# A change to a kernel

A Trainium2 kernel in raw Bass. Each change is traced through the code before it is run; then its result is given, and at the end why.

## The inputs

From the reference program:

~~~python
kernel_name = 'mk_gnn_resnorm_d4_gnn_r32_71d8be'
~~~

The reference program's inputs, by name, type and shape:

~~~text
x: float32 [3125, 128]
src: int32 [53125]
dst: int32 [53125]
edge_attr_128: float32 [53125, 128]
edge_type_4: int32 [53125]
L2_gnn_W: float32 [4, 128, 128]
L2_gnn_att_vectors: float32 [5, 4, 64]
L2_gnn_confounder_probs: float32 [5]
L2_gnn_edge_importance: float32 [4]
L2_gnn_bias: float32 [128]
L3_gnn_W1: float32 [256, 128]
L3_gnn_b1: float32 [128]
L3_gnn_W2: float32 [128, 128]
L3_gnn_b2: float32 [128]
~~~

## The kernel

This version passes the check below. Parts that the changes do not touch are left out, as marked.

~~~python
from contextlib import ExitStack
import concourse.bass as bass
from concourse import mybir
F32 = mybir.dt.float32
BF16 = mybir.dt.bfloat16
I32 = mybir.dt.int32
ALU = mybir.AluOpType
ACT = mybir.ActivationFunctionType
AX = mybir.AxisListType
P = 128
LN_EPS = 1e-5
MOB_EPS = 1e-7
NEG = -1e30
G = 5
RB = 4
# ... lines 16 to 22 stand in the diff
    def __init__(self, eng, sem):
        self.eng, self.sem, self.n, self.seen = eng, sem, 0, 0
    def restart(self):
        self.eng.sem_clear(self.sem)
        self.n = self.seen = 0
    def go(self, ins):
        self.n += 1
        ins.then_inc(self.sem, 1)
        return self.n
    def link(self, ins):
        self.need(self.go(ins))
    def need(self, n):
        if n > self.seen:
            self.eng.wait_ge(self.sem, n)
            self.seen = n
def build_program(nc, x, src, dst, edge_attr, edge_type, W2n, att, conf, importance, bias2,
                  W1m, b1m, W2m, b2m, out):
    N, D = x.shape
    E = src.shape[0]
    NTILE = -(-N // P)
    NP = NTILE * P
    NGRP = NTILE // G
    T, H, K = W2n.shape[0], att.shape[1], att.shape[0]
    C = D // H
    HK = H * K
    LD = E // 125
    assert NTILE % G == 0 and E % 125 == 0 and D == P and NP > N and LD % HIST_COLS == 0
    NCHUNK = LD // HIST_COLS
# ... lines 51 to 57 stand in the diff
        return nc.dram_tensor(name, shape, dt, kind="Internal").ap()
    node_tab = dram("node_tab", [NP, 4], I32)
    h_tab = [dram(f"h_tab{i}", [NP, D]) for i in range(3)]
    m_tab = dram("m_tab", [NP, MW])
    t_tab = dram("t_tab", [NP, T * TW])
    src_pad = dram("src_pad", [E + W], I32)
    type_pad = dram("type_pad", [E + W], I32)
    unit_hi = [sum(-(-d // RB) + 1 for d in deg_max[:g]) for g in range(NGRP + 1)]
    NLIST = max(unit_hi[g] + NWIN[g] * UPW for g in range(NGRP)) + 1
    slot_node = dram("slot_node", [NLIST, P, SLOTS], I32)
    slot_typed = dram("slot_typed", [NLIST, P, SLOTS], I32)
    def flat(ap):
        names = "abcd"[:len(ap.shape)]
        ap = ap.rearrange(" ".join(names) + " -> (" + " ".join(names) + ")") if len(ap.shape) > 1 else ap
        return ap.rearrange("(n o) -> n o", o=1)
    ctx = ExitStack()
    with ctx:
        made = {}
        def unique(name):
            made[name] = made.get(name, 0) + 1
            return name if made[name] == 1 else f"{name}_{made[name]}"
        def sb(name, shape, dt=F32, c=ctx):
            return c.enter_context(nc.sbuf_tensor(unique(name), shape, dt))
        def psum(name, shape, c):
            return c.enter_context(nc.psum_tensor(unique(name), shape, F32))
        def sem(name, c):
            return c.enter_context(nc.semaphore(unique(name)))
# ... lines 85 to 90 stand in the diff
        real = sb("real", [P, NTILE])
        ctl = sb("ctl", [1, 64], I32)
        ident = sb("ident", [P, P])
# ... lines 94 to 100 stand in the diff
            return bounds(eng, UB, NGRP + 1, list(range(NGRP + 1)), unit_hi)
        with ExitStack() as c0:
            cnt = sb("cnt", [P, NTILE], F32, c0)
            low = sb("low", [P, P], F32, c0)
            high = sb("high", [P, P], F32, c0)
            ones = sb("ones", [P, P], F32, c0)
            nodeid = sb("nodeid", [P, NTILE], I32, c0)
            dsts = sb("dsts", [125, LD], I32, c0)
            dlo = sb("dlo", [125, LD], I32, c0)
            dhi = sb("dhi", [125, LD], I32, c0)
# ... lines 111 to 113 left out
            zi = sb("zi", [1, W], I32, c0)
            with ExitStack() as c1, nc.Block() as block:
                masked, filled, loaded, copied, split, cleared = (
                    sem(n, c1) for n in ("masked", "filled", "loaded", "copied", "split", "cleared"))
                @block.gpsimd
                def _(pool):
                    pool.memset(ident[:], 0.0).then_inc(filled, 1)
# ... lines 121 to 123 left out
                    pool.affine_select(out=ident[:], in_=ident[:], compare_op=ALU.not_equal, fill=1.0, base=0,
                                       pattern=[[-1, P]], channel_multiplier=1).then_inc(masked, 1)
                    pool.affine_select(out=low[:], in_=low[:], compare_op=ALU.is_gt, fill=0.0, base=0,
                                       pattern=[[-1, P]], channel_multiplier=1).then_inc(masked, 1)
                    pool.affine_select(out=high[:], in_=high[:], compare_op=ALU.is_gt, fill=0.0, base=0,
                                       pattern=[[1, P]], channel_multiplier=-1).then_inc(masked, 1)
                    pool.iota(nodeid[:], pattern=[[P, NTILE]], base=0, channel_multiplier=1).then_inc(masked, 1)
                    pool.iota(iota_w[:], pattern=[[1, W]], base=0, channel_multiplier=0,
                              allow_small_or_imprecise_dtypes=True).then_inc(masked, 1)
                    pool.iota(iol[:], pattern=[[1, P]], base=0, channel_multiplier=0,
                              allow_small_or_imprecise_dtypes=True).then_inc(masked, 1)
                @block.sync
                def _(sp):
                    sp.dma_start(dsts[:], dst.rearrange("(p n) -> p n", p=125)).then_inc(loaded, 16)
                    sp.dma_start(src_pad[0:E].rearrange("(p n) -> p n", p=125),
                                 src.rearrange("(p n) -> p n", p=125)).then_inc(copied, 16)
                    sp.dma_start(type_pad[0:E].rearrange("(p n) -> p n", p=125),
                                 edge_type.rearrange("(p n) -> p n", p=125)).then_inc(copied, 16)
                    sp.dma_start(h_tab[0][0:N, :], x).then_inc(copied, 16)
                    sp.wait_ge(cleared, 2)
                    sp.dma_start(src_pad[E:E + W].rearrange("(o n) -> o n", o=1), zi[:]).then_inc(copied, 16)
                    sp.dma_start(type_pad[E:E + W].rearrange("(o n) -> o n", o=1), zi[:]).then_inc(copied, 16)
                    sp.dma_start(h_tab[0][N:NP, :], zeros[0:NP - N, 0:D]).then_inc(copied, 16)
                    sp.wait_ge(copied, 96)
                @block.vector
                def _(dve):
                    dve.memset(zeros[:], 0.0).then_inc(cleared, 1)
                    dve.memset(zi[:], 0).then_inc(cleared, 1)
                    dve.memset(ones[:], 1.0).then_inc(split, 1)
                    dve.wait_ge(loaded, 16)
                    dve.tensor_scalar(dlo[:], dsts[:], P - 1, None, ALU.bitwise_and).then_inc(split, 1)
                    dve.tensor_scalar(dhi[:], dsts[:], 7, None, ALU.arith_shift_right).then_inc(split, 1)
                    dve.wait_ge(split, 3)
                    dve.tensor_copy(dlof[:], dlo[:]).then_inc(split, 1)
                    dve.tensor_copy(dhif[:], dhi[:]).then_inc(split, 1)
            with ExitStack() as c1:
# ... lines 160 to 163 left out
                zeroed = sem("zeroed", c1)
                hot = [sem(f"hot{i}", c1) for i in range(2)]
                hot_used = [sem(f"hot_used{i}", c1) for i in range(2)]
                counted, degrees = sem("counted", c1), sem("degrees", c1)
# ... lines 168 to 172 left out
                with nc.Block() as block:
# ... lines 174 to 194 left out
                    def _(pe):
                        def products(b):
                            for j in range(HIST_COLS):
                                mm = pe.matmul(count_ps[:, 0:NTILE], hlo[b][:, j, :], hhi[b][:, j, :],
# ... lines 199 to 203 left out
                        pe.matmul(count_ps[:, :], zb[:], zeros[:].bitcast(BF16)[:, 0:512], start=True, stop=False,
                                  skip_group_check=True)
# ... lines 206 to 211 left out
            with ExitStack() as c1:
# ... lines 213 to 217 left out
                onesc = sb("onesc", [P, NTILE], F32, c1)
# ... lines 219 to 223 left out
                cf = sb("cf", [1, 64], F32, c1)
                ci = sb("ci", [1, 64], I32, c1)
                row_ps = psum("row_ps", [P, 7 * 512], c1)
                pre_ps = psum("pre_ps", [P, 512], c1)
                diag_made, row_made, row_kept, prefixed, ordered, placed, read_back, own = (
                    sem(n, c1) for n in ("diag_made", "row_made", "row_kept", "prefixed", "ordered",
                                         "placed", "read_back", "own"))
                with nc.Block() as block:
                    @block.tensor
                    def _(pe):
                        pe.matmul(pre_ps[:, 0:NTILE], high[:], cnt[:], start=True, stop=True)
                        pe.matmul(pre_ps[:, 32:32 + NTILE], ones[:], cnt[:], start=True, stop=True).then_inc(prefixed, 1)
                        pe.wait_ge(diag_made, 1)
                        df = diag[:].rearrange("p t j -> p (t j)")
                        for b in range(-(-NP // 512)):
                            e = min(NP, 512 * b + 512)
                            mm = pe.matmul(row_ps[:, 512 * b:e], ones[:], df[:, 512 * b:e], start=True, stop=True)
                            mm.then_inc(row_made, 1)
                    @block.scalar
                    def _(act):
                        for b in range(-(-NP // 512)):
                            e = min(NP, 512 * b + 512)
                            act.wait_ge(row_made, b + 1)
                            act.activation(drow[:, 512 * b:e], row_ps[:, 512 * b:e], ACT.Copy).then_inc(row_kept, 1)
                    @block.vector
                    def _(dve):
                        s = Steps(dve, own)
                        dve.tensor_tensor(diag[:], ident[:].unsqueeze(1).to_broadcast([P, NTILE, P]),
                                          cnt[:].unsqueeze(2).to_broadcast([P, NTILE, P]), ALU.mult).then_inc(diag_made, 1)
# ... lines 253 to 260 left out
                        for t in range(NTILE):
# ... lines 262 to 269 left out
                            s.go(dve.scalar_tensor_tensor(out=diag[:, 0, :], in0=mine, scalar=deg, in1=low[:],
                                                          op0=ALU.is_ge, op1=ALU.mult, accum_out=part[:, 2, t:t + 1]))
# ... lines 272 to 281 left out
                        dve.sem_inc(ordered, 1)
                        dve.wait_ge(read_back, 16)
                        s.link(dve.tensor_copy(nodef[:], node[:]))
                        s.link(dve.tensor_scalar(rdeg[:], nodef[:, :, 1], 1.0, None, ALU.max))
# ... lines 286 to 292 stand in the diff
                            s.link(dve.tensor_scalar(raw, raw, span.bit_length() - 1, None, ALU.arith_shift_right))
# ... lines 294 to 304 stand in the diff
                    @block.gpsimd
                    def _(pool):
                        pool.wait_ge(ordered, 1)
                        for t in range(NTILE):
                            pool.indirect_dma_start(node_tab, bass.IndirectOffsetOnAxis(ap=pos[:, t:t + 1], axis=0),
                                                    rec[:, t, :], None).then_inc(placed, 16)
                    @block.sync
                    def _(sp):
                        sp.wait_ge(placed, 16 * NTILE)
                        sp.dma_start(node[:], node_tab.rearrange("(t p) c -> p t c", p=P)).then_inc(read_back, 16)
                        sp.wait_ge(read_back, 16)
        with ExitStack() as c1:
            offi = sb("offi", [P, G], I32, c1)
            off = sb("off", [P, G], F32, c1)
            wsrc = sb("wsrc", [P, G, W], I32, c1)
            wtyp = sb("wtyp", [P, G, W], I32, c1)
            end = sb("end", [P, NTILE], F32, c1)
            start_of = sb("start_of", [P, NTILE], F32, c1)
            val = sb("val", [P, G, W], F32, c1)
# ... lines 324 to 327 left out
            offsets, windows, listed, written, list_free, own, gone, features, marker = (
                sem(n, c1) for n in ("offsets", "windows", "listed", "written", "list_free", "own", "gone",
                                     "features", "marker"))
            with nc.Block() as block:
                def each_turn(eng, body):
                    wn = bounds(eng, WB, NGRP, [1] * NGRP, NWIN)
                    ub = unit_bounds(eng)
# ... lines 335 to 341 left out
                def _(pool):
                    for t in range(NTILE):
                        pool.indirect_dma_start(X[:, t, :], None, h_tab[0],
                                                bass.IndirectOffsetOnAxis(ap=node[:, t, 2:3], axis=0)).then_inc(features, 16)
                    def body(g, w, turn, u0):
                        pool.wait_ge(offsets, turn + 1)
                        pool.sem_inc(marker, 1)
                        for k in range(G):
                            pool.indirect_dma_start(wsrc[:, k, :], None, flat(src_pad),
                                                    bass.IndirectOffsetOnAxis(ap=offi[:, k:k + 1], axis=0)).then_inc(windows, 16)
                            pool.indirect_dma_start(wtyp[:, k, :], None, flat(type_pad),
                                                    bass.IndirectOffsetOnAxis(ap=offi[:, k:k + 1], axis=0)).then_inc(windows, 16)
# ... lines 354 to 356 left out
                def _(dve):
                    s = Steps(dve, own)
                    dve.tensor_tensor(end[:], nodef[:, :, 0], nodef[:, :, 1], ALU.add).then_inc(gone, 1)
                    dve.wait_ge(gone, 1)
                    def body(g, w, turn, u0):
                        s.restart()
                        cols = slice(g * G, (g + 1) * G)
                        s.link(dve.tensor_scalar(off[:], start_of[:, cols], float(E), None, ALU.min))
                        dve.tensor_copy(offi[:], off[:]).then_inc(offsets, 1)
# ... lines 366 to 382 left out
                    dve.tensor_copy(start_of[:], nodef[:, :, 0]).then_inc(gone, 1)
# ... lines 384 to 386 left out
                def _(sp):
# ... lines 388 to 403 left out
                    sp.sem_inc(marker, 1)
# ... lines 405 to 419 left out
        def gather_unit(pool, u, table, slot, rows, slots_in, rows_in, rows_free, marker):
            for q in range(RB):
                pool.wait_ge(slots_in[q], 16 * u + 16)
                pool.wait_ge(rows_free[q], u + 1)
                pool.sem_inc(marker, 1)
# ... lines 425 to 440 left out
                    def _(sp):
                        for one in (*pass_sems[0], *pass_sems[1], pass_marker):
                            sp.sem_clear(one)
# ... lines 444 to 451 left out
        def add_rows(pe, acc, rows, start=False):
            pe.matmul(acc[:, 0:4 * P].rearrange("p (k d) -> p k d", k=4), ident[:], rows[:, 0:4, 0:D],
                      start=start, stop=False, skip_group_check=True)
            return pe.matmul(acc[:, 4 * P:5 * P], ident[:], rows[:, 4, 0:D], start=start, stop=False,
                             skip_group_check=True)
        def clear_sums(pe, acc):
            pe.matmul(acc[:, 0:4 * P], ident[:], zeros[:], start=True, stop=False, skip_group_check=True)
            pe.matmul(acc[:, 4 * P:5 * P], ident[:], zeros[:, 0:P], start=True, stop=False, skip_group_check=True)
        def cols(g):
            return slice(g * G, (g + 1) * G)
        def wide(ap, n=D):
            return ap.unsqueeze(2).to_broadcast([P, G, n])
# ... lines 464 to 477 left out
        for layer in range(3):
            with ExitStack() as c1:
                rows, slot, slots_in, rows_in, rows_free, marker = pass_memory(c1, D)
                acc = psum("acc", [P, 2, 1024], c1)
                own, summed, stored = sem("own", c1), sem("summed", c1), sem("stored", c1)
                with nc.Block() as block:
                    @block.sync
                    def _(sp):
                        load_slots(sp, slot_node, slot, slots_in, rows_in)
                    @block.gpsimd
                    def _(pool):
                        ub = unit_bounds(pool)
                        def store(g):
                            pool.wait_ge(summed, g + 1)
# ... lines 492 to 501 left out
                    def _(pe):
                        ub = unit_bounds(pe)
                        for q in range(RB):
                            pe.sem_inc(rows_free[q], 1)
                        for g in range(NGRP):
                            if g >= 2:
                                pe.wait_ge(summed, g - 1)
                            clear_sums(pe, acc[:, g % 2, :])
                            with pe.Fori(ub[g], ub[g + 1]) as u:
                                for q in range(RB):
                                    pe.wait_ge(rows_in[q], (16 * G) * u + 16 * G)
                                    add_rows(pe, acc[:, g % 2, :], rows[q]).then_inc(rows_free[q], 1)
                    @block.vector
                    def _(dve):
                        ub = unit_bounds(dve)
                        s = Steps(dve, own)
                        for g in range(NGRP):
                            if layer == 0:
                                s.link(dve.tensor_scalar(RES[:, cols(g), :], X[:, cols(g), :], 2.0, None, ALU.mult))
                            dve.wait_ge(rows_free[RB - 1], ub[g + 1] + 1)
# ... lines 522 to 527 left out
                            dve.sem_inc(summed, 1)
# ... lines 529 to 534 left out
        with ExitStack() as c1:
# ... lines 536 to 538 left out
            own, std_in, std_out, staged = (sem(n, c1) for n in ("own", "std_in", "std_out", "staged"))
            stored = [sem(f"stored{i}", c1) for i in range(2)]
# ... lines 541 to 561 left out
                def _(act):
                    for g in range(NGRP):
                        roots(act, st, std_in, std_out, g)
                @block.gpsimd
                def _(pool):
                    for g in range(NGRP):
                        pool.wait_ge(staged, g + 1)
                        scatter_group(pool, g, m_tab, lambda t: stage[g % 2][:, t - g * G, :], stored[g % 2])
                    pool.wait_ge(stored[0], 16 * G * ((NGRP + 1) // 2))
                    pool.wait_ge(stored[1], 16 * G * (NGRP // 2))
        with ExitStack() as c1:
            gam = sb("gam", [P, NTILE], F32, c1)
            with ExitStack() as c2:
                rows, slot, slots_in, rows_in, rows_free, marker = pass_memory(c2, MW)
                junk = sb("junk", [P, 2 * G, D], F32, c2)
                us = sb("us", [P, G, D], F32, c2)
                gp = sb("gp", [P, NGRP, 2, G], F32, c2)
                o2 = sb("o2", [P, NGRP, G], F32, c2)
                two = lambda name, n: [sb(f"{name}{i}", [P, n, G], F32, c2) for i in range(2)]
                sdd, den, nn, mix, mm = two("sdd", 3), two("den", 2), two("nn", 2), two("mix", 3), two("mm", 4)
                tmp, one = two("tmp", 4), two("one", 2)
                s3 = sb("s3", [P, 3, G], F32, c2)
                p3 = sb("p3", [P, 3, G], F32, c2)
                quad = sb("quad", [P, 4, G], F32, c2)
                ab = sb("ab", [P, 2, G], F32, c2)
                nb = sb("nb", [P, 2, G], F32, c2)
                bab = sb("bab", [P, 2, G], F32, c2)
                dn = sb("dn", [P, G], F32, c2)
                z4 = sb("z4", [P, 4, G], F32, c2)
                z2 = sb("z2", [P, 2, G], F32, c2)
# ... lines 592 to 597 stand in the diff
                        load_slots(sp, slot_node, slot, slots_in, rows_in)
                    @block.gpsimd
                    def _(pool):
                        ub = unit_bounds(pool)
# ... lines 602 to 607 stand in the diff
                        for g in range(NGRP):
                            with act.Fori(ub[g], ub[g + 1]) as u:
                                for q in range(RB):
                                    act.wait_ge(scale_in, u * RB + (q + 1))
                                    for k in range(G):
# ... lines 613 to 618 stand in the diff
                        s = Steps(dve, own)
# ... lines 620 to 625 stand in the diff
                        def each(ap, n):
                            return ap.unsqueeze(1).to_broadcast([P, n, G])
                        def message(g, u, q):
                            R, c, i = rows[q], cols(g), q % 2
                            s2, valid = R[:, :, D], R[:, :, D + 1]
                            sd, dot, dd = sdd[i], sdd[i][:, 1, :], d2[:, c]
                            dve.wait_ge(rows_in[q], (16 * G) * u + 16 * G)
                            for k in range(G):
                                d = s.go(dve.tensor_tensor_reduce(junk[:, k, :], R[:, k, 0:D], X[:, g * G + k, :], 1.0, 0.0,
                                                                  ALU.mult, ALU.add, sdd[i][:, 1, k:k + 1]))
                                yield
# ... lines 637 to 679 left out
                        def add_message(g, u, q, side):
# ... lines 681 to 726 left out
                            next(side, None)
# ... lines 728 to 730 left out
                            next(side, None)
                            s.need(t)
                            t = s.go(TT(S2, z2[:, 0, :], z2[:, 1, :], ALU.add))
                            next(side, None)
                            dve.wait_ge(scaled, u * RB + (q + 1))
                            for k in range(G):
                                t = s.go(STT(out=O[:, g * G + k, :], in0=R[:, k, 0:D], scalar=bab[:, 0, k:k + 1],
                                             in1=us[:, k, :], op0=ALU.mult, op1=ALU.add))
                                next(side, None)
                            s.need(t)
# ... lines 741 to 751 stand in the diff
                                    add_message(g, u, q, side)
                        s.restart()
                        s.link(dve.tensor_copy(gam[:].rearrange("p (g k) -> p g k", g=NGRP), gp[:, :, 0, :]))
            with ExitStack() as c2:
                junk = sb("junk", [P, NTILE, D], F32, c2)
                st = sb("st", [P, 4, G], F32, c2)
                sq = sb("sq", [P, G, D], F32, c2)
                names = "n2 xo nrm nc lp lm z th f ok y2 xy den c1 c2 t".split()
                v = {n: sb("w_" + n, [P, NTILE], F32, c2) for n in names}
                V = {n: v[n][:] for n in names}
                own, roots_in, roots_out, std_in, std_out = (
                    sem(n, c2) for n in ("own", "roots_in", "roots_out", "std_in", "std_out"))
                with nc.Block() as block:
                    @block.scalar
                    def _(act):
                        act.wait_ge(roots_in, 1)
                        act.activation(V["nrm"], V["n2"], ACT.Sqrt).then_inc(roots_out, 1)
                        act.wait_ge(roots_in, 2)
                        act.activation(V["lp"], V["lp"], ACT.Ln).then_inc(roots_out, 1)
                        act.activation(V["lm"], V["lm"], ACT.Ln).then_inc(roots_out, 1)
                        act.wait_ge(roots_in, 3)
                        act.activation(V["th"], V["z"], ACT.Tanh).then_inc(roots_out, 1)
                        for g in range(NGRP):
                            roots(act, st, std_in, std_out, g)
                    @block.vector
                    def _(dve):
                        s = Steps(dve, own)
                        TT, TS, STT = dve.tensor_tensor, dve.tensor_scalar, dve.scalar_tensor_tensor
# ... lines 780 to 836 left out
        with ExitStack() as c1:
# ... lines 838 to 842 left out
            cf = sb("cf", [P, K], F32, c1)
# ... lines 844 to 850 left out
            loaded, zeroed, own, turned, kept, vecs, vkept, exp_in, exp_out, staged = (
                sem(n, c1) for n in ("loaded", "zeroed", "own", "turned", "kept", "vecs", "vkept", "exp_in",
                                     "exp_out", "staged"))
            x_turned, x_kept, multiplied = (sem(n, c1) for n in ("x_turned", "x_kept", "multiplied"))
            stored = [sem(f"stored{i}", c1) for i in range(2)]
            with nc.Block() as block:
                @block.sync
                def _(sp):
                    sp.dma_start(Wt[:], W2n.rearrange("t i o -> i t o")).then_inc(loaded, 16)
                    sp.dma_start(cf[:], conf.rearrange("(o k) -> o k", o=1).to_broadcast([P, K])).then_inc(loaded, 16)
                    sp.dma_start(imp[:], importance.rearrange("(o k) -> o k", o=1).to_broadcast([P, T])).then_inc(loaded, 16)
                    sp.dma_start(bias[:], bias2.rearrange("(o k) -> o k", o=1).to_broadcast([P, D])).then_inc(loaded, 16)
# ... lines 863 to 893 left out
                def _(act):
                    act.wait_ge(exp_in, 1)
                    act.activation(cf[:], cf[:], ACT.Exp, accum_out=cs[:, 1:2]).then_inc(exp_out, 1)
                    for t in range(NTILE):
                        act.wait_ge(x_turned, t + 1)
                        if t >= 2:
                            act.wait_ge(multiplied, t - 1)
                        act.activation(xT[t % 2][:], turn_ps[:, t % 2, 0:D], ACT.Copy).then_inc(x_kept, 1)
# ... lines 902 to 943 left out
                def _(pool):
                    for t in range(NTILE):
                        pool.wait_ge(staged, t + 1)
                        pool.indirect_dma_start(t_tab, bass.IndirectOffsetOnAxis(ap=node[:, t, 2:3], axis=0),
                                                stage[t % 2][:].rearrange("p t n -> p (t n)"), None
                                                ).then_inc(stored[t % 2], 16)
                    pool.wait_ge(stored[0], 16 * ((NTILE + 1) // 2))
                    pool.wait_ge(stored[1], 16 * (NTILE // 2))
# ... lines 952 to 968 left out
        def pair_memory(c, width):
            pairs, slot, slots_in, rows_in, rows_free, marker = pass_memory(c, width, pairs=True)
            return pairs, [pairs[q // 2][:, q % 2] for q in range(RB)], slot, slots_in, rows_in, rows_free, marker
        with ExitStack() as c1:
            pairs, rows, slot, slots_in, rows_in, rows_free, marker = pair_memory(c1, TW)
# ... lines 974 to 984 left out
            own, exp_in, exp_out, blank, copied = (
                sem(n, c1) for n in ("own", "exp_in", "exp_out", "blank", "copied"))
            kept_out = [sem(f"kept_out{p}", c1) for p in range(NPAIR)]
            with nc.Block() as block:
                @block.sync
                def _(sp):
                    load_slots(sp, slot_typed, slot, slots_in, rows_in)
                @block.gpsimd
                def _(pool):
                    ub = unit_bounds(pool)
                    for g in range(NGRP):
                        with pool.Fori(ub[g], ub[g + 1]) as u:
                            gather_unit(pool, u, t_rows, slot, rows, slots_in, rows_in, rows_free, marker)
                @block.scalar
                def _(act):
                    ub = unit_bounds(act)
# ... lines 1001 to 1025 left out
                def _(dve):
                    ub = unit_bounds(dve)
                    s = Steps(dve, own)
                    TT = dve.tensor_tensor
# ... lines 1030 to 1091 left out
        for again in (False, True):
            with ExitStack() as c1:
                if again:
                    pairs, rows, slot, slots_in, rows_in, rows_free, marker = pair_memory(c1, TW)
                    sc = sb("sc", [P, G2, HK], F32, c1)
                    al = sb("al", [P, G2, H], F32, c1)
                else:
                    pairs = [sb(f"kept{p}", [P, G2, SW], F32, c1) for p in range(NPAIR)]
                    kept_in = [sem(f"kept_in{p}", c1) for p in range(NPAIR)]
                    kept_free = [sem(f"kept_free{p}", c1) for p in range(NPAIR)]
# ... lines 1102 to 1105 left out
                acc = psum("acc", [P, 2, 1024], c1)
                own, exp_in, exp_out, weighted, added, closed, summed = (
                    sem(n, c1) for n in ("own", "exp_in", "exp_out", "weighted", "added", "closed", "summed"))
                at0 = CB if again else BB
                hi = [max(n - CAP, 0) for n in unit_hi] if again else [min(n, CAP) for n in unit_hi]
# ... lines 1111 to 1122 left out
                with nc.Block() as block:
# ... lines 1124 to 1139 left out
                        def _(pool):
                            each_unit(pool, lambda g, u: gather_unit(pool, u, t_rows, slot, rows, slots_in, rows_in,
                                                                     rows_free, marker))
                    @block.scalar
                    def _(act):
                        def body(g, u):
                            for p in range(NPAIR):
                                act.wait_ge(exp_in, u * NPAIR + (p + 1))
                                act.activation(wgt[:], wgt[:], ACT.Exp).then_inc(exp_out, 1)
                        each_unit(act, body)
                    @block.tensor
                    def _(pe):
                        def clear(g):
                            if g >= 2:
                                pe.wait_ge(summed, g - 1)
                            clear_sums(pe, acc[:, g % 2, :])
                        def body(g, u):
                            for p in range(NPAIR):
                                pe.wait_ge(weighted, u * NPAIR + (p + 1))
                                add_rows(pe, acc[:, g % 2, :], wrow[p][:, 0:G])
                                add_rows(pe, acc[:, g % 2, :], wrow[p][:, G:G2]).then_inc(added, 1)
                        each_unit(pe, body, before=clear, after=lambda g, n: pe.matmul(
                            acc[:, g % 2, 5 * P:6 * P], ident[:], zeros[:, 0:P], start=True, stop=True,
                            skip_group_check=True).then_inc(closed, 1))
                    @block.vector
                    def _(dve):
                        s = Steps(dve, own)
                        TT = dve.tensor_tensor
# ... lines 1168 to 1173 left out
                        dve.sem_inc(added, NPAIR)
                        def body(g, u):
                            s.restart()
                            for p in range(NPAIR):
# ... lines 1178 to 1188 left out
                                dve.wait_ge(added, u * NPAIR + (p + 1))
# ... lines 1190 to 1198 left out
                        def take(g, n):
                            s.restart()
                            dve.wait_ge(closed, g + 1)
                            dve.wait_ge(added, n * NPAIR + NPAIR)
                            s.link(TT(RES[:, cols(g), :], RES[:, cols(g), :],
                                      acc[:, g % 2, 0:5 * P].rearrange("p (k d) -> p k d", k=G), ALU.add))
                            dve.sem_inc(summed, 1)
                        each_unit(dve, body, after=take)
        with ExitStack() as c1:
            sq = sb("sq", [P, G, D], F32, c1)
            st = sb("st", [P, 4, G], F32, c1)
            own, std_in, std_out = (sem(n, c1) for n in ("own", "std_in", "std_out"))
            with nc.Block() as block:
                @block.scalar
                def _(act):
                    for g in range(NGRP):
                        roots(act, st, std_in, std_out, g)
                @block.vector
                def _(dve):
                    s = Steps(dve, own)
                    for g in range(NGRP):
# ... lines 1220 to 1299 stand in the diff
            b2 = sb("b2", [P, D], F32, c1)
            inT = [sb(f"inT{i}", [P, 2 * D], F32, c1) for i in range(2)]
            hT = [sb(f"hT{i}", [P, D], F32, c1) for i in range(2)]
            sq = sb("sq", [P, G, D], F32, c1)
            st = sb("st", [P, 4, G], F32, c1)
            in_ps = psum("in_ps", [P, 2, 512], c1)
            h_ps = psum("h_ps", [P, 2, 512], c1)
            y_ps = psum("y_ps", [P, 2, 512], c1)
            loaded, own, turned, kept, hidden, active, outed, taken, std_in, std_out, normed, stored = (
                sem(n, c1) for n in ("loaded", "own", "turned", "kept", "hidden", "active", "outed", "taken",
                                     "std_in", "std_out", "normed", "stored"))
            with nc.Block() as block:
                @block.sync
                def _(sp):
                    sp.dma_start(Wa[:], W1m.rearrange("(a i) o -> i a o", a=2)).then_inc(loaded, 16)
                    sp.dma_start(Wb[:], W2m).then_inc(loaded, 16)
                    sp.dma_start(b1[:], b1m.rearrange("(d o) -> d o", o=1)).then_inc(loaded, 16)
                    sp.dma_start(b2[:], b2m.rearrange("(o d) -> o d", o=1).to_broadcast([P, D])).then_inc(loaded, 16)
                @block.tensor
                def _(pe):
                    pe.wait_ge(loaded, 64)
                    for t in range(NTILE):
                        b = t % 2
# ... lines 1323 to 1329 stand in the diff
                        pe.wait_ge(active, t + 1)
                        if t >= 2:
                            pe.wait_ge(taken, t - 1)
                        pe.matmul(y_ps[:, b, 0:D], hT[b][:], Wb[:], start=True, stop=True).then_inc(outed, 1)
                @block.scalar
                def _(act):
                    act.wait_ge(loaded, 64)
                    for t in range(NTILE):
                        b = t % 2
                        act.wait_ge(turned, t + 1)
                        act.activation(inT[b][:], in_ps[:, b, 0:2 * D], ACT.Copy).then_inc(kept, 1)
                        act.wait_ge(hidden, t + 1)
                        act.activation(hT[b][:], h_ps[:, b, 0:D], ACT.Relu, bias=b1[:, 0:1]).then_inc(active, 1)
                    for g in range(NGRP):
                        roots(act, st, std_in, std_out, g)
                @block.vector
                def _(dve):
                    s = Steps(dve, own)
                    dve.wait_ge(loaded, 64)
                    for t in range(NTILE):
                        s.link(dve.tensor_tensor(RES[:, t, :], X[:, t, :], b2[:], ALU.add))
                        dve.wait_ge(outed, t + 1)
                        s.link(dve.tensor_tensor(RES[:, t, :], RES[:, t, :], y_ps[:, t % 2, 0:D], ALU.add))
                        dve.sem_inc(taken, 1)
                    for g in range(NGRP):
                        normalise(s, dve, None, g, RES, sq, st, std_in, std_out, g)
                        dve.sem_inc(normed, 1)
                @block.gpsimd
                def _(pool):
                    for g in range(NGRP):
                        pool.wait_ge(normed, g + 1)
                        for k in range(G):
                            t = g * G + k
                            pool.indirect_dma_start(out, bass.IndirectOffsetOnAxis(ap=node[:, t, 2:3], axis=0),
                                                    RES[:, t, :], None, bounds_check=N - 1, oob_is_err=False
                                                    ).then_inc(stored, 16)
                    pool.wait_ge(stored, 16 * NTILE)
# ... lines 1367 to 1388 left out
~~~

## The check

Each version is built for the chip and then run in the instruction-level simulator with its race detector on. The run must end, and the outputs must be finite and agree with the reference within bounds. A version can fail by a data race, a semaphore race, a deadlock, NaN or inf, wrong values, a read of memory that it has not written, or a refusal by the build. The simulator fills memory that was never written with NaN and refuses most reads of bytes that still belong to an earlier tile.

## Change 1, to the kernel above

~~~diff
--- before.py
+++ after.py
@@ -16,7 +16,6 @@
 SLOTS = RB * G
 W = 32
 UPW = W // RB
-AR = 8
 CAP = 64
 HIST_COLS = 25
 class Steps:
@@ -51,7 +50,6 @@
     deg_max = [E] + [E // (g * G * P) for g in range(1, NGRP)]
     NU = sum(-(-d // RB) + 1 for d in deg_max)
     NWIN = [-(-d // W) + 1 for d in deg_max]
-    ATT_TURNS = [-(-d // AR) + 1 for d in deg_max]
     MW = D + 4
     TW = D + HK + T
     def dram(name, shape, dt=F32):
@@ -85,6 +83,7 @@
         X = sb("X", [P, NTILE, D])
         RES = sb("RES", [P, NTILE, D])
         O = sb("O", [P, NTILE, D])
+        ATT = sb("ATT", [P, NTILE, D])
         node = sb("node", [P, NTILE, 4], I32)
         nodef = sb("nodef", [P, NTILE, 4])
         rdeg = sb("rdeg", [P, NTILE])
@@ -94,7 +93,7 @@
         zeros = sb("zeros", [P, 4 * P])
         iota_w = sb("iota_w", [P, W])
         d2 = sb("d2", [P, NTILE])
-        UB, WB, AB, BB, CB = 0, 8, 16, 24, 32
+        UB, WB, BB, CB = 0, 8, 24, 32
         def bounds(eng, at, n, lo, hi):
             return [eng.value_load(ctl[0:1, at + i:at + i + 1], min_val=lo[i], max_val=hi[i]) for i in range(n)]
         def unit_bounds(eng):
@@ -286,7 +285,7 @@
                         s.link(dve.reciprocal(rdeg[:], rdeg[:]))
                         s.link(dve.tensor_scalar(real[:], nodef[:, :, 2], float(N), None, ALU.is_lt))
                         top = node[0:1, 0:NTILE:G, 1]
-                        for at0, span in ((UB, RB), (AB, AR), (24, W)):
+                        for at0, span in ((UB, RB), (24, W)):
                             raw = ci[:, at0:at0 + NGRP]
                             s.link(dve.tensor_copy(raw, top))
                             s.link(dve.tensor_scalar(raw, raw, span - 1, None, ALU.add))
@@ -294,11 +293,10 @@
                             s.link(dve.tensor_scalar(raw, raw, 1, None, ALU.max))
                         s.link(dve.memset(ctl[:], 0))
                         s.link(dve.tensor_copy(ctl[:, WB:WB + NGRP], ci[:, 24:24 + NGRP]))
-                        for at0 in (UB, AB):
-                            s.link(dve.tensor_copy(cf[:, at0:at0 + NGRP], ci[:, at0:at0 + NGRP]))
-                            s.link(dve.tensor_tensor_scan(cf[:, 32 + at0:32 + at0 + NGRP], onesc[0:1, 0:NGRP],
-                                                          cf[:, at0:at0 + NGRP], 0.0, ALU.mult, ALU.add))
-                            s.link(dve.tensor_copy(ctl[:, at0 + 1:at0 + 1 + NGRP], cf[:, 32 + at0:32 + at0 + NGRP]))
+                        s.link(dve.tensor_copy(cf[:, UB:UB + NGRP], ci[:, UB:UB + NGRP]))
+                        s.link(dve.tensor_tensor_scan(cf[:, 32 + UB:32 + UB + NGRP], onesc[0:1, 0:NGRP],
+                                                      cf[:, UB:UB + NGRP], 0.0, ALU.mult, ALU.add))
+                        s.link(dve.tensor_copy(ctl[:, UB + 1:UB + 1 + NGRP], cf[:, 32 + UB:32 + UB + NGRP]))
                         s.link(dve.tensor_scalar(ctl[:, BB:BB + NGRP + 1], ctl[:, UB:UB + NGRP + 1], CAP, None, ALU.min))
                         s.link(dve.tensor_scalar(ctl[:, CB:CB + NGRP + 1], ctl[:, UB:UB + NGRP + 1], CAP, None, ALU.max))
                         s.link(dve.tensor_scalar(ctl[:, CB:CB + NGRP + 1], ctl[:, CB:CB + NGRP + 1], -CAP, None, ALU.add))
@@ -592,6 +590,18 @@
                 w2 = sb("w2", [P, 2, G], F32, c2)
                 g2 = sb("g2", [P, 2, G], F32, c2)
                 own, scaled, scale_in = sem("own", c2), sem("scaled", c2), sem("scale_in", c2)
+                attr = [sb(f"attr{k}", [P, RB, D], F32, c2) for k in range(G)]
+                offs = sb("offs", [P, G], I32, c2)
+                off = sb("off", [P, G], F32, c2)
+                at0 = sb("at0", [P, NTILE], F32, c2)
+                end = sb("end", [P, NTILE], F32, c2)
+                eid = sb("eid", [P, G, RB], F32, c2)
+                val = sb("val", [P, G, RB], F32, c2)
+                val2 = sb("val2", [P, G, RB], F32, c2)
+                acc = psum("acc", [P, 2, 1024], c2)
+                offsets, masked, added, summed = (sem(n, c2) for n in ("offsets", "masked", "added", "summed"))
+                attr_in = [sem(f"attr_in{k}", c2) for k in range(G)]
+                mask_after = {1: (0, 1), 2: (2, 3), 3: (4,)}
                 with nc.Block() as block:
                     @block.sync
                     def _(sp):
@@ -602,6 +612,28 @@
                         for g in range(NGRP):
                             with pool.Fori(ub[g], ub[g + 1]) as u:
                                 gather_unit(pool, u, m_tab, slot, rows, slots_in, rows_in, rows_free, marker)
+                                pool.wait_ge(offsets, u + 1)
+                                pool.wait_ge(added, u + 1)
+                                pool.sem_inc(marker, 1)
+                                for k in range(G):
+                                    pool.indirect_dma_start(attr[k][:].rearrange("p r d -> p (r d)"), None, flat(edge_attr),
+                                                            bass.IndirectOffsetOnAxis(ap=offs[:, k:k + 1], axis=0)
+                                                            ).then_inc(attr_in[k], 16)
+                    @block.tensor
+                    def _(pe):
+                        ub = unit_bounds(pe)
+                        pe.sem_inc(added, 1)
+                        for g in range(NGRP):
+                            if g >= 2:
+                                pe.wait_ge(summed, g - 1)
+                            clear_sums(pe, acc[:, g % 2, :])
+                            with pe.Fori(ub[g], ub[g + 1]) as u:
+                                for k in range(G):
+                                    pe.wait_ge(masked, u * G + (G + k + 1))
+                                    for r in range(RB):
+                                        mm = pe.matmul(acc[:, g % 2, k * P:(k + 1) * P], ident[:], attr[k][:, r, :],
+                                                       start=False, stop=False, skip_group_check=True)
+                                mm.then_inc(added, 1)
                     @block.scalar
                     def _(act):
                         ub = unit_bounds(act)
@@ -613,6 +645,16 @@
                                         a = act.activation(us[:, k, :], O[:, g * G + k, :], ACT.Copy,
                                                            scale=ab[:, 0, k:k + 1])
                                     a.then_inc(scaled, 1)
+                                    for k in mask_after.get(q, ()):
+                                        act.wait_ge(attr_in[k], 16 * u + 16)
+                                        for r in range(RB):
+                                            a = act.activation(attr[k][:, r, :], attr[k][:, r, :], ACT.Copy,
+                                                               scale=val[:, k, r:r + 1])
+                                        a.then_inc(masked, 1)
+                            act.wait_ge(added, ub[g + 1] + 1)
+                            act.activation(ATT[:, cols(g), :], acc[:, g % 2, 0:5 * P].rearrange("p (k d) -> p k d", k=G),
+                                           ACT.Copy).then_inc(summed, 1)
+                        act.wait_ge(summed, NGRP)
                     @block.vector
                     def _(dve):
                         ub = unit_bounds(dve)
@@ -620,6 +662,9 @@
                         TT, TS, STT = dve.tensor_tensor, dve.tensor_scalar, dve.scalar_tensor_tensor
                         for a in (O, gp, o2):
                             s.go(dve.memset(a[:], 0.0))
+                        s.go(TT(end[:], nodef[:, :, 0], nodef[:, :, 1], ALU.add))
+                        s.go(dve.tensor_copy(at0[:], nodef[:, :, 0]))
+                        dve.sem_inc(masked, G)
                         s.need(s.n)
                         for q in range(RB):
                             dve.sem_inc(rows_free[q], 1)
@@ -741,11 +786,34 @@
                             dve.sem_inc(rows_free[q], 1)
                             for _ in side:
                                 pass
+                        def reads(g, u):
+                            c = cols(g)
+                            dve.wait_ge(masked, u * G + G)
+                            t = s.go(TS(off[:], at0[:, c], float(E - RB), None, ALU.min))
+                            yield
+                            s.need(t)
+                            s.go(TS(offs[:], off[:], float(D), None, ALU.mult))
+                            t = s.go(TT(eid[:], iota_w[:, 0:RB].unsqueeze(1).to_broadcast([P, G, RB]), wide(off[:], RB),
+                                        ALU.add))
+                            yield
+                            s.need(t)
+                            s.go(TT(val[:], eid[:], wide(at0[:, c], RB), ALU.is_ge))
+                            t = s.go(TT(val2[:], eid[:], wide(end[:, c], RB), ALU.is_lt))
+                            yield
+                            s.need(t)
+                            s.go(TS(at0[:, c], at0[:, c], float(RB), None, ALU.add))
+                            t = s.go(TT(val[:], val[:], val2[:], ALU.mult))
+                            yield
+                            s.need(t)
+                            dve.sem_inc(offsets, 1)
                         ready = [0, 0]
                         for g in range(NGRP):
                             with dve.Fori(ub[g], ub[g + 1]) as u:
                                 s.restart()
+                                other = reads(g, u)
                                 for _ in message(g, u, 0):
+                                    next(other, None)
+                                for _ in other:
                                     pass
                                 for q in range(RB):
                                     side = message(g, u, q + 1) if q + 1 < RB else iter(())
@@ -1220,80 +1288,6 @@
                         normalise(s, dve, None, g, RES, sq, st, std_in, std_out, g)
                         s.link(dve.tensor_copy(X[:, cols(g), :], RES[:, cols(g), :]))
         with ExitStack() as c1:
-            attr = [sb(f"attr{k}", [P, AR, D], F32, c1) for k in range(G)]
-            offs = [sb(f"offs{k}", [P, 1], I32, c1) for k in range(G)]
-            off = sb("off", [P, G], F32, c1)
-            at0 = sb("at0", [P, NTILE], F32, c1)
-            end = sb("end", [P, NTILE], F32, c1)
-            eid = sb("eid", [P, G, AR], F32, c1)
-            val = sb("val", [P, G, AR], F32, c1)
-            val2 = sb("val2", [P, G, AR], F32, c1)
-            acc = psum("acc", [P, 2, 1024], c1)
-            own, offsets, masked, added, summed, marker = (
-                sem(n, c1) for n in ("own", "offsets", "masked", "added", "summed", "marker"))
-            attr_in = [sem(f"attr_in{k}", c1) for k in range(G)]
-            with nc.Block() as block:
-                def turn_bounds(eng):
-                    hi = [sum(ATT_TURNS[:g]) for g in range(NGRP + 1)]
-                    return bounds(eng, AB, NGRP + 1, list(range(NGRP + 1)), hi)
-                @block.gpsimd
-                def _(pool):
-                    tb = turn_bounds(pool)
-                    for g in range(NGRP):
-                        with pool.Fori(tb[g], tb[g + 1]) as i:
-                            pool.wait_ge(offsets, i + 1)
-                            pool.sem_inc(marker, 1)
-                            for k in range(G):
-                                pool.wait_ge(added, i * G + (k + 1))
-                                pool.sem_inc(marker, 1)
-                                pool.indirect_dma_start(attr[k][:].rearrange("p r d -> p (r d)"), None, flat(edge_attr),
-                                                        bass.IndirectOffsetOnAxis(ap=offs[k][:], axis=0)
-                                                        ).then_inc(attr_in[k], 16)
-                @block.vector
-                def _(dve):
-                    tb = turn_bounds(dve)
-                    s = Steps(dve, own)
-                    TT, TS = dve.tensor_tensor, dve.tensor_scalar
-                    s.link(TT(end[:], nodef[:, :, 0], nodef[:, :, 1], ALU.add))
-                    s.link(dve.tensor_copy(at0[:], nodef[:, :, 0]))
-                    for g in range(NGRP):
-                        c = cols(g)
-                        with dve.Fori(tb[g], tb[g + 1]) as i:
-                            s.restart()
-                            s.link(TS(off[:], at0[:, c], float(E - AR), None, ALU.min))
-                            for k in range(G):
-                                s.go(TS(offs[k][:], off[:, k:k + 1], float(D), None, ALU.mult))
-                            s.need(s.n)
-                            dve.sem_inc(offsets, 1)
-                            s.link(TT(eid[:], iota_w[:, 0:AR].unsqueeze(1).to_broadcast([P, G, AR]), wide(off[:], AR), ALU.add))
-                            s.link(TT(val[:], eid[:], wide(at0[:, c], AR), ALU.is_ge))
-                            s.link(TT(val2[:], eid[:], wide(end[:, c], AR), ALU.is_lt))
-                            s.link(TT(val[:], val[:], val2[:], ALU.mult))
-                            s.link(TS(at0[:, c], at0[:, c], float(AR), None, ALU.add))
-                            for k in range(G):
-                                dve.wait_ge(attr_in[k], 16 * i + 16)
-                                s.link(TT(attr[k][:], attr[k][:], val[:, k, :].unsqueeze(2).to_broadcast([P, AR, D]), ALU.mult))
-                                dve.sem_inc(masked, 1)
-                        s.restart()
-                        dve.wait_ge(added, tb[g + 1] * G + G)
-                        s.link(dve.tensor_copy(O[:, c, :], acc[:, g % 2, 0:5 * P].rearrange("p (k d) -> p k d", k=G)))
-                        dve.sem_inc(summed, 1)
-                @block.tensor
-                def _(pe):
-                    tb = turn_bounds(pe)
-                    pe.sem_inc(added, G)
-                    for g in range(NGRP):
-                        if g >= 2:
-                            pe.wait_ge(summed, g - 1)
-                        clear_sums(pe, acc[:, g % 2, :])
-                        with pe.Fori(tb[g], tb[g + 1]) as i:
-                            for k in range(G):
-                                pe.wait_ge(masked, i * G + (k + 1))
-                                for r in range(AR):
-                                    mm = pe.matmul(acc[:, g % 2, k * P:(k + 1) * P], ident[:], attr[k][:, r, :],
-                                                   start=False, stop=False, skip_group_check=True)
-                                mm.then_inc(added, 1)
-        with ExitStack() as c1:
             Wa = sb("Wa", [P, 2, D], F32, c1)
             Wb = sb("Wb", [P, D], F32, c1)
             b1 = sb("b1", [P, 1], F32, c1)
@@ -1323,7 +1317,7 @@
                         if t >= 2:
                             pe.wait_ge(kept, t - 1)
                         pe.transpose(in_ps[:, b, 0:D], X[:, t, :], ident[:])
-                        pe.transpose(in_ps[:, b, D:2 * D], O[:, t, :], ident[:]).then_inc(turned, 1)
+                        pe.transpose(in_ps[:, b, D:2 * D], ATT[:, t, :], ident[:]).then_inc(turned, 1)
                         pe.wait_ge(kept, t + 1)
                         pe.matmul(h_ps[:, b, 0:D], Wa[:, 0, :], inT[b][:, 0:D], start=True, stop=False)
                         pe.matmul(h_ps[:, b, 0:D], Wa[:, 1, :], inT[b][:, D:2 * D], start=False, stop=True).then_inc(hidden, 1)
~~~

### Trace

1. The diff, hunk by hunk.
 - Constants `AR`, `ATT_TURNS` and `AB` go away; `UB, WB, BB, CB = 0, 8, 24, 32` keep their numbers.
 - `ATT` [P, NTILE, D] fp32 is added for the whole kernel.
 - The `ctl` build loses its second span: the `ci`, `cf` and `ctl` columns at 16.
 - The Möbius scope gains `attr0..4` [P, 4, 128], `offs`, `off`, `at0`, `end`, `eid`, `val`, `val2`, PSUM `acc` [P, 2, 1024], semaphores `offsets`, `masked`, `added`, `summed`, `attr_in0..4`, and `mask_after`.
 - Pool gains five attribute gathers per unit. A tensor program appears. Scalar masks `attr` and evacuates `acc` into `ATT`. Vector gains two setup instructions, `sem_inc(masked, G)` and the generator `reads`.
 - The old attribute scope is removed; the final transposes read `ATT` in place of `O`.

2. Control table. Does anything printed still read the `AB` columns? `AB` served only `turn_bounds`, which is removed. `unit_bounds` reads UB 0..5; `ctl` is first zeroed with `memset(ctl[:], 0)`, then columns 1.. are written from the scan at `cf[:, 32 + UB:...]`. The inputs at `cf[:, UB:UB + NGRP]` are copied just before, and each is linked. Columns 24.. of `ci` are moved to WB before BB is written in `ctl`, a different buffer. Unchanged in value.

3. Turn count. A unit now carries RB = 4 attribute rows per node instead of 8 per turn. Units per group are `max(ceil(top/4), 1)`, with `top` taken from the group's first node, which is the bound the row lists already use. For degree 10: three units, `at0` = s, s+4, s+8, and masks keep 4, 4, 2 rows. Coverage is complete.

4. Offsets and bounds. `off = min(at0, E - RB)`, `offs = off * D`; a gather moves RB*D = 512 elements, so its last element is at most (E-4)*128 + 511 = E*128 - 1. Does the clamp shift rows wrongly? `eid = off + r`, and `val = (eid >= at0) * (eid < end)`, so shifted-in rows below `at0` are masked and an exhausted node gets all zeros. `iota_w` has 32 columns and 0..3 are used. `at0` and `end` are written in setup and covered by `s.need(s.n)`.

5. Vector dependencies in `reads`. `off` is followed by `s.need(t)` before `offs` and `eid`; the next need covers `eid` before `val` and `val2`. `at0 += RB` is issued only after the need on `val2`, so both comparisons have read the old value. The last need covers the `at0` update, the product and `offs`, since its own count exceeds theirs. Only then `dve.sem_inc(offsets, 1)`. The Trainium skill's page on VectorE says a same-engine read after write needs the semaphore; each such pair has one. `s.restart()` clears `own` at the unit's start; all counts from `reads` have been waited for by its final need, and setup's by `s.need(s.n)`.

6. Reuse of `offs` and `val`. In unit u, `reads` starts with `dve.wait_ge(masked, u * G + G)`. At u=0 that is 5, met by the vector engine's own `sem_inc(masked, G)`. At u=1 it is 10: scalar must have masked all five tiles of unit 0, which needs all five `attr_in` at 16, so each gather has finished with `offs`, and scalar's reads of `val` are done. Could the vector's 5 and scalar's increments trade places? Scalar's first follows `attr_in[0]`, which follows `offsets` ≥ 1, which follows the 5. No.

7. Scalar masking. `wait_ge(attr_in[k], 16 * u + 16)`, then four Copy activations with `scale=val[:, k, r:r + 1]`, in place; the fourth raises `masked`. The order is 0,1 after q=1, 2,3 after q=2, 4 after q=3, so counts rise 6, 7, 8, 9, 10 for k = 0..4. The Trainium skill's ScalarE page allows a per-partition pointer scale, and its TensorE page gives ScalarE a strict FIFO queue, so the last increment covers the four activations. The values of `val` reach scalar through `offsets`, the gather and `attr_in`.

8. Tensor program. PE waits `masked >= u*G + G + k + 1`: at u=0, 6 to 10; at u=7, 41 to 45. Is `mm.then_inc(added, 1)` per tile or per unit? Its indentation puts it outside the k loop: one per unit. With the initial 1, unit u ends at u+2. Pool waits `added >= u + 1`, meaning units up to u-1 are multiplied before `attr` is overwritten. The count agrees, and the gather at u+1 is also the only one in flight on its semaphore. Matmuls complete in program order, so the increment on the last one covers all twenty.

9. PSUM. `acc` is 8 KiB, four banks; parity g%2 takes two. `clear_sums` starts both banks with zeros, so the later `start=False` products of k=0..3 (first bank) and k=4 (columns 512..639, second bank) accumulate. Could scalar's read meet a PE write in one bank? It waits `added >= ub[g + 1] + 1`, the total after the group's last unit; PE then works on the other parity and waits `summed >= g - 1` before returning. At g=2, summed ≥ 1 means group 0 was read. One ScalarE instruction across two banks is permitted on trn2 by the Trainium skill's errata page. With NGRP = 5, the trailing `act.wait_ge(summed, NGRP)` makes the copies complete.

10. Deadlock. Unit u, cycle by cycle: vector waits `rows_in[0]`, then `masked` for u-1. Scalar's masks of u-1 need pool's gathers of u-1, whose `offsets` came in unit u-1 before any `add_message`, and whose `added >= u` needs only unit u-2. Pool then reaches the row gathers of u, which need `rows_free` from the vector's finished unit u-1. Scalar waits on `attr_in` between q=1 and q=2, delaying `scaled` for q=2, but those gathers, once pool is past the row gathers of u, need only `offsets` of u, finished by `for _ in other` before `add_message` of q=0, and `added` from u-1. At u=0 all initial credits exist: `added` 1, `masked` 5, `rows_free` 1. Group end: scalar waits for PE, PE for masks already issued. No cycle among the printed waits; `load_slots` is left out but its call and inputs are not altered.

11. `ATT`. Scalar writes all five groups' columns in the Möbius block; the final transposes read it blocks later, for every t. No printed line between writes it. Removing the attribute scope removes every wait on its own semaphores with it, and its overwrite of `O` had only the final transpose as printed reader.

12. Space. `row_ps` of 7 banks suggests NTILE 25, so `ATT` is 12,800 bytes and the Möbius scope gains about 11 KiB. The four node-wide tiles take 51,200 bytes of roughly 208 KiB, and printed scopes are tens of KiB. The full total cannot be formed, but nothing printed comes near it.

13. Weighing. The riskiest new access is the gather into single-buffered `attr[k]` with `offs` and `val` rewritten each unit; `pool.wait_ge(added, u + 1)` and `dve.wait_ge(masked, u * G + G)` close it. What remains uncertain is confined to omitted lines and space. The forecast is that it passes.

Verdict before the run: it passes the check (chance of passing: 88 in 100).

### Result

The version passed the check.

## Why change 1 passed

A near version failed with a data race:

~~~text
RaceCondition: Single-core race (core 0)
WRITE(val_2) without proper synchronization with prior op READ(val_2) which is Activation instruction #49, but this WRITE is only synchronized with Activation instructions through #48.
Prior Instruction I-5774 : ACT Activation wait:S[attr_in4]>=R[Activation_tmp_5735] out=[dt.float32@attr4_set:[[512, 128], [1, 128]]] in=[dt.float32@attr4_set:[[512, 128], [1, 128]], 0, dt.float32@val_2_set+16:[[20, 128], [1, 1]], 0] func=ActivationFunctionType.Copy 
[cut]
~~~

From that version to this one:

~~~diff
--- before.py
+++ after.py
@@ -600,6 +600,5 @@
                 val2 = sb("val2", [P, G, RB], F32, c2)
                 acc = psum("acc", [P, 2, 1024], c2)
-                offsets, masks_used, masked, added, summed = (
-                    sem(n, c2) for n in ("offsets", "masks_used", "masked", "added", "summed"))
+                offsets, masked, added, summed = (sem(n, c2) for n in ("offsets", "masked", "added", "summed"))
                 attr_in = [sem(f"attr_in{k}", c2) for k in range(G)]
                 mask_after = {1: (0, 1), 2: (2, 3), 3: (4,)}
@@ -631,5 +630,5 @@
                             with pe.Fori(ub[g], ub[g + 1]) as u:
                                 for k in range(G):
-                                    pe.wait_ge(masked, u * G + (k + 1))
+                                    pe.wait_ge(masked, u * G + (G + k + 1))
                                     for r in range(RB):
                                         mm = pe.matmul(acc[:, g % 2, k * P:(k + 1) * P], ident[:], attr[k][:, r, :],
@@ -653,5 +652,4 @@
                                                                scale=val[:, k, r:r + 1])
                                         a.then_inc(masked, 1)
-                                act.sem_inc(masks_used, 1)
                             act.wait_ge(added, ub[g + 1] + 1)
                             act.activation(ATT[:, cols(g), :], acc[:, g % 2, 0:5 * P].rearrange("p (k d) -> p k d", k=G),
@@ -667,5 +665,5 @@
                         s.go(TT(end[:], nodef[:, :, 0], nodef[:, :, 1], ALU.add))
                         s.go(dve.tensor_copy(at0[:], nodef[:, :, 0]))
-                        dve.sem_inc(masks_used, 1)
+                        dve.sem_inc(masked, G)
                         s.need(s.n)
                         for q in range(RB):
@@ -791,5 +789,5 @@
                         def reads(g, u):
                             c = cols(g)
-                            dve.wait_ge(masks_used, u + 1)
+                            dve.wait_ge(masked, u * G + G)
                             t = s.go(TS(off[:], at0[:, c], float(E - RB), None, ALU.min))
                             yield
~~~

The easiest break is the reuse of `val`: scalar reads it for tile 4 late in a unit, and vector rewrites it early in the next. `dve.wait_ge(masked, u * G + G)` keeps it right, because `a.then_inc(masked, 1)` sits on the last of the four activations that read `val[:, k, r:r + 1]`.

The near version waited on `masks_used`, raised by a separate `act.sem_inc(masks_used, 1)` after the activations. Its message names the read of `val_2` at offset 16, which is k = 4, r = 0, into `attr4`, as ACT instruction #49, while the write is synchronized only through #48. The trailing increment did not cover those reads. `val_2` is the second tensor named `val`, by `unique`.

The message reports only the missing order; the rule behind it is on the Trainium skill's PSUM page: an increment on a sequencer-only instruction can fire while earlier engine work is in flight, so it belongs on the producing instruction.

Seeding `masked` with G = 5 makes unit 0 pass at 5 and unit 1 need 10. It also moves the PE wait to `u * G + (G + k + 1)`, so unit 0 waits for 6 to 10.

On a chip. No chip run of this version is shown, and a pass in the simulator leaves that open.

The trace in hindsight. The forecast was right. Steps 6 and 7 decided it: the vector's wait for 10 at u=1 needs all five tile increments, each attached to a fourth activation, so the reads of `val` are over. One clause of step 5 is false: only the comparison into `val` reads `at0`, while the one into `val2` reads `end`. The update of `at0` still comes after both, so nothing turned on it. Step 10 rested on the left-out body of `load_slots` and the rest of `gather_unit`, and step 12 on an inferred NTILE of 25 and a total that could not be formed. The pass settles, for the simulator, the space doubt and the doubt about omitted lines.

To carry over. When a single-buffered operand that a compute instruction reads is rewritten by another engine each loop trip, check that the semaphore releasing it is incremented by the last instruction that reads it, by a later compute instruction of the same engine, or by an instruction issued behind a wait for that read, not by a separate increment after it with no wait for that read and no explicit drain between, and recount every waiter if that semaphore gains a starting credit.
